# A change to a kernel

A Trainium2 kernel in raw Bass for eight cores. Each change is traced through the code before it is run; then its result is given, and at the end why.

## The inputs

From the reference program:

~~~python
kernel_name = 'mk_seq_preln_d1_jaxref_1024_0ae864'
def setup_inputs(seed: int = 0):
    np.random.seed(seed)
    _w = jnp.asarray
    def _L0_attn_setup():
        import jax, jax.numpy as jnp
        import numpy as np
        D_MODEL = 1024
        SCALE = float(np.sqrt(D_MODEL))
        key = jax.random.key(seed)
        k1, k2, k3 = jax.random.split(key, 3)
        input_data = jax.random.normal(k1, (4, 2048, D_MODEL), dtype=jnp.float32)
        qk = jax.random.normal(k2, (D_MODEL, D_MODEL), dtype=jnp.float32) / SCALE
        ov = jax.random.normal(k3, (D_MODEL, D_MODEL), dtype=jnp.float32) / SCALE
        return {'input_data': input_data, 'qk': qk, 'ov': ov}
    _L0_attn_in = _L0_attn_setup()
    def _L0_ffn_setup():
        import jax, jax.numpy as jnp
        import numpy as np
        from jax import lax
        DIM = 1024
        N_EXPERTS = 16
        TOPK = 4
        N_GROUPS = 4
        TOPK_GROUPS = 2
        ROUTE_SCALE = 1.0
        INTER = 512
        SHARED_INTER = 2 * INTER
        def _gate(x, gate_w):
            T = x.shape[0]
            logits = x @ gate_w.T
            scores = jax.nn.softmax(logits.astype(jnp.float32), axis=-1)
            original_scores = scores
            g = scores.reshape(T, N_GROUPS, N_EXPERTS // N_GROUPS)
            group_scores = g.max(axis=-1)
            _, gidx = lax.top_k(group_scores, TOPK_GROUPS)
            gmask = jnp.zeros_like(group_scores).at[jnp.arange(T)[:, None], gidx].set(1.0)
            masked = (g * gmask[..., None]).reshape(T, N_EXPERTS)
            _, indices = lax.top_k(masked, TOPK)
            weights = jnp.take_along_axis(original_scores, indices, axis=1)
            weights = weights * ROUTE_SCALE
            return (weights.astype(x.dtype), indices)
        key = jax.random.key(seed)
        ks = jax.random.split(key, 8)
        s = lambda fan_in: 1.0 / np.sqrt(fan_in)
        return {'x': jax.random.normal(ks[0], (2, 1024, DIM), dtype=jnp.float32), 'gate_w': jax.random.normal(ks[1], (N_EXPERTS, DIM), dtype=jnp.float32) * s(DIM), 'w1': jax.random.normal(ks[2], (N_EXPERTS, DIM, INTER), dtype=jnp.float32) * s(DIM), 'w2': jax.random.normal(ks[3], (N_EXPERTS, INTER, DIM), dtype=jnp.float32) * s(INTER), 'w3': jax.random.normal(ks[4], (N_EXPERTS, DIM, INTER), dtype=jnp.float32) * s(DIM), 'ws1': jax.random.normal(ks[5], (DIM, SHARED_INTER), dtype=jnp.float32) * s(DIM), 'ws2': jax.random.normal(ks[6], (SHARED_INTER, DIM), dtype=jnp.float32) * s(SHARED_INTER), 'ws3': jax.random.normal(ks[7], (DIM, SHARED_INTER), dtype=jnp.float32) * s(DIM)}
    _L0_ffn_in = _L0_ffn_setup()
    _d = {
        "L0_attn_input_data": _L0_attn_in["input_data"],
        "L0_attn_qk": _L0_attn_in["qk"],
        "L0_attn_ov": _L0_attn_in["ov"],
        "L0_ffn_gate_w": _L0_ffn_in["gate_w"],
        "L0_ffn_w1": _L0_ffn_in["w1"],
        "L0_ffn_w2": _L0_ffn_in["w2"],
        "L0_ffn_w3": _L0_ffn_in["w3"],
        "L0_ffn_ws1": _L0_ffn_in["ws1"],
        "L0_ffn_ws2": _L0_ffn_in["ws2"],
        "L0_ffn_ws3": _L0_ffn_in["ws3"],
    }
    _x0 = _d["L0_attn_input_data"]
    _d["L0_attn_input_data"] = jax.random.normal(jax.random.fold_in(jax.random.key(seed), 1), (2, 8192, 1024), dtype=_x0.dtype)
    del _x0
    return _d
~~~

## The kernel

This version passes the check below. Parts that the changes do not touch are left out, as marked.

~~~python
import contextlib
import numpy as np
import concourse.bass as bass
import concourse.mybir as mybir
from concourse.bass_utils import run_bass_kernel_spmd
F32 = mybir.dt.float32
BF16 = mybir.dt.bfloat16
I32 = mybir.dt.int32
U32 = mybir.dt.uint32
AF = mybir.ActivationFunctionType
ALU = mybir.AluOpType
AX = mybir.AxisListType
D = 1024
SEQ = 8192
NSLOT = 16
NT = NSLOT * 128
NPANEL = 8
PKT = 8
# ... lines 19 to 24 left out
NTH = NT // TCH
GT = 16 * NSLOT
TOPK = 4
NTILE = (TOPK * NT + NEXP * 127) // 128
NROW = NTILE * 128
NW = NEXP * 128
WCOL = 12288
# ... lines 32 to 38 stand in the diff
    return STREAM[i % NSTR] + i // NSTR
TAB = {}
# ... lines 41 to 45 left out
JOBS = []
for _p in range(NPANEL):
    for _m in range(2 * _p, NSLOT):
        JOBS.append((_p, _m))
FIRST = [next(j for j, (p, m) in enumerate(JOBS) if p == q) for q in range(NPANEL)] + [len(JOBS)]
NUNIT = NSLOT + NPANEL * PKT
NQ = 32
NCONV = NEXP * WCOL // CVW
UNITS = [("own", k) for k in range(4)]
for _k in range(4):
    UNITS += [("own", 4 + _k), ("key", 2 * _k), ("key", 2 * _k + 1)]
NFRONT = len(UNITS)
UNITS += [("own", _k) for _k in range(8, NSLOT)] + [("key", _k) for _k in range(PKT, NPANEL * PKT)]
# ... lines 59 to 64 left out
TURNS = [n for n in range(NUNIT) if ON_PE[n]]
TURN_DMA = [n for n in range(NUNIT) if not ON_PE[n]]
def finish_at(m):
    return FIRST[m // 2] + m % 2 if m >= 2 else 14 + m
def attention_order():
# ... lines 70 to 93 left out
    def after(j):
        for m in range(NSLOT):
# ... lines 96 to 100 left out
            elif d == 5:
                order.append(("fov", m))
    def cols_job(n):
        p = UNITS[n][1] // PKT
        return FIRST[p - 1] if p >= 2 else 0
    turn = NFRONT
    for j in range(len(JOBS)):
        order.append(("qk", j))
# ... lines 109 to 112 left out
        if j >= 2:
            order.append(("pv", j - 2))
        if 1 <= j < 9:
            order += [("q", 15 + 2 * j), ("qe", 15 + 2 * j)]
        while nu < NUNIT and UNIT_JOB[nu] <= j:
            order.append(("unit", nu))
# ... lines 119 to 124 left out
    j = len(JOBS)
    order += [("ll", j - 1), ("pt", j - 1), ("pv", j - 2)]
    after(j)
    order.append(("pv", j - 1))
# ... lines 129 to 141 stand in the diff
BANK = [use for use in ORDER if use[0] in ("tp", "ftp") or (use[0] == "q" and use[1] >= 16)]
BANK = [use for use in BANK if use[0] != "tp" or use[1] >= NFRONT]
STGB = [n % 5 if n < NFRONT else n % 3 for n in range(NUNIT)]
STGN = [STGB[:n + 1].count(STGB[n]) for n in range(NUNIT)]
STGP = [max([q for q in range(n) if STGB[q] == STGB[n]], default=-1) for n in range(NUNIT)]
QENG = ["A" if g < 16 or g % 2 == 0 else "V" for g in range(NQ)]
QA = [QENG[:g].count("A") for g in range(NQ + 1)]
QV = [QENG[:g].count("V") for g in range(NQ + 1)]
VBUF = [0, 1, 0, 1, 2, 0, 1, 2]
SUSERS = [(what, k) for what, k in ORDER if what in ("qk", "fov")]
SUIX = {use: i for i, use in enumerate(SUSERS)}
class Once:
# ... lines 154 to 156 left out
    def wait_ge(self, sem, value):
        if value > self.got.get(sem.name, 0):
            self.eng.wait_ge(sem, value)
            self.got[sem.name] = value
def _bcast(ap, inner):
    return bass.AP(ap.tensor, ap.offset, [list(ap.ap[0]), list(ap.ap[1]), [0, inner]])
def b3(a, inner):
    return a.rearrange("p (a b) -> p a b", b=inner)
def build_program():
    nc = bass.Bass("TRN2", target_bir_lowering=False)
    x_seq = nc.dram_tensor("x_seq", [SEQ, D], F32, kind="ExternalInput").ap()
    x_own = nc.dram_tensor("x_own", [NSLOT, 128, D], F32, kind="ExternalInput").ap()
# ... lines 169 to 180 left out
    with contextlib.ExitStack() as stk:
        def sem(name):
            return stk.enter_context(nc.semaphore(name))
# ... lines 184 to 195 left out
        STG2 = sb("STG2", [128, D], F32, attn)
        XOWNF = sb("XOWNF", [128, D], F32, attn)
        FT = sb("FT", [128, D], BF16, attn)
        MASKBB = sb("MASKBB", [128, 512], BF16, attn)
        def acc(m):
            return ACC[:, m * D:(m + 1) * D]
        def smc(c, n=1):
            return SM[:, c:c + n]
        def stg(n):
# ... lines 205 to 212 left out
        def lncell(n, k, count=1):
            at = [32, 40, 96, 104][n % 4] + k
            return SM[:, at:at + 1] if count == 1 else SM[:, at:at + 9:8]
        Q = sb("Q", [128, 8 * NT], BF16, attn)
# ... lines 217 to 225 left out
        PS_S = [ps("PS_SE", [128, 1024], F32, pan), ps("PS_SO", [128, 1024], F32, pan)]
# ... lines 227 to 232 left out
        consts_set, cv_done = sem("consts_set"), sem("cv_done")
        idb_in, mask_in, ovb_in = sem("idb_in"), sem("mask_in"), sem("ovb_in")
        qkb_in = [sem(f"qkb_in{i}") for i in range(4)]
        o_tp, o_ev = sem("o_tp"), sem("o_ev")
        s13_in, s2_in = [sem("s13_in0"), sem("s13_in1")], [sem("s2_in0"), sem("s2_in1")]
        x_ld = [sem(f"x_ld{i}") for i in range(5)]
        u_stat, u_scale, u_norm = sem("u_stat"), sem("u_scale"), sem("u_norm")
        xt_in = [sem(f"xt_in{i}") for i in range(8)]
        q_mm, q_evv, q_eva = sem("q_mm"), sem("q_evv"), sem("q_eva")
# ... lines 242 to 248 stand in the diff
        def kslice(buf, dch, lo, n):
            return KP[buf][:, dch * 1024 + lo: dch * 1024 + lo + n]
        def vslice(p, kt, lo, n):
# ... lines 252 to 257 stand in the diff
                return ROWS[:, (k % 4) * D:(k % 4 + 1) * D]
            return vslice(k // PKT, k % PKT, 0, 1024)
        def unit_cols(n):
            kind, k = UNITS[n]
            if kind == "own":
                at = ((k // 4) % 2) * 4096
                return b3(XLNT[:, at: at + 4096], 512)[:, :, (k % 4) * 128:(k % 4 + 1) * 128]
            kt = k % PKT
            return b3(KP[(k // PKT) % 2][:, :], 1024)[:, :, kt * 128:(kt + 1) * 128]
        def turn_out(n):
            return PSPT if n < NFRONT and n % 2 else PSTP
        def rows_free(w, k):
# ... lines 270 to 275 stand in the diff
        def q_taken(w, g):
            w.wait_ge(q_eva, QA[g])
# ... lines 278 to 280 left out
        def width(j):
            p, m = JOBS[j]
            return 512 if m == 2 * p else 1024
        def nresc(j):
            return max(j + 1 - FIRST[1], 0)
        def last_job(m):
            return FIRST[m // 2] + m % 2
# ... lines 288 to 293 left out
        def bank_free(w, use):
# ... lines 295 to 298 left out
            elif what == "q":
# ... lines 300 to 302 left out
        def cols_free(w, n):
            kind, k = UNITS[n]
            if kind == "own":
                if k >= 8:
                    w.wait_ge(q_mm, 8 * (k // 4 - 1))
            elif k >= 2 * PKT:
                w.wait_ge(qk_done, FIRST[k // PKT - 1])
        def s_free(w, k):
            if k >= 2:
# ... lines 312 to 314 left out
                else:
                    w.wait_ge(f_add, n + 1)
        def att_sync(s):
            w = Once(s)
            def transpose(n):
                w.wait_ge(u_norm, n + 1)
# ... lines 321 to 324 left out
                s.dma_start_transpose(unit_cols(n), unit_row(n)).then_inc(xt_in[i % 8], 16)
            for what, n in LOADS:
# ... lines 327 to 335 stand in the diff
                    src = x_own[k] if kind == "own" else x_seq[k * 128:(k + 1) * 128, :]
                    s.dma_start(stg(n), src).then_inc(x_ld[STGB[n]], 16)
        def att_gpsimd(g):
# ... lines 339 to 344 left out
            for q in range(4):
                cols = slice(q * 2048, (q + 1) * 2048)
                w.wait_ge(u_norm, 2 * q)
# ... lines 348 to 350 left out
            for what, k in ORDER:
# ... lines 352 to 354 left out
                elif what == "qk":
                    due += CONV_RATE[JOBS[k][0]] if k >= 2 else 0.0
                    while c < min(NCONV, int(due)):
                        w.wait_ge(qk_done, k + 1)
                        convert(g, c)
                        c += 1
                    if k == len(JOBS) - 4:
                        w.wait_ge(pv_done, FIRST[6])
                        g.dma_start(WS[0][:, 0:8192], w_img[NEXP][:, 0:8192]).then_inc(s13_in[0], 16)
                    elif k == len(JOBS) - 1:
                        w.wait_ge(u_norm, NUNIT)
                        g.dma_start(WS[0][:, 8192:WCOL], w_img[NEXP][:, 8192:WCOL]).then_inc(s2_in[0], 16)
                        w.wait_ge(qk_done, FIRST[7])
                        g.dma_start(WS[1][:, 0:8192], w_img[NEXP + 1][:, 0:8192]).then_inc(s13_in[1], 16)
        def convert(g, c):
            n, lo = c // 6, (c % 6) * CVW
            src = w_img[n][:, lo: lo + CVW]
            rows = slice(n * 128, (n + 1) * 128)
            dst = wb13[rows, lo: lo + CVW] if lo < 8192 else wb2[rows, lo - 8192: lo - 8192 + CVW]
            g.dma_start(dst, src).then_inc(cv_done, 16)
        def att_vector(v):
            w = Once(v)
            w.wait_ge(consts_set, 4)
            def unit(u):
                w.wait_ge(x_ld[STGB[u]], 16 * STGN[u])
                w.wait_ge(u_norm, u - 3)
                w.wait_ge(u_stat, 4 * u)
                v.bn_stats(BST[:, 0:6], stg(u)[:, 0:512]).then_inc(u_stat, 1)
                v.bn_stats(BST[:, 6:12], stg(u)[:, 512:1024]).then_inc(u_stat, 1)
                w.wait_ge(u_stat, 4 * u + 2)
                at = [32, 40, 96, 104][u % 4]
                v.bn_aggr(SM[:, at:at + 2], BST[:, :]).then_inc(u_stat, 1)
                w.wait_ge(u_stat, 4 * u + 3)
                v.tensor_scalar(lncell(u, NMEAN), lncell(u, MEAN), -1.0, None, ALU.mult).then_inc(u_stat, 1)
            def tp(n):
                w.wait_ge(o_tp, TURNS.index(n) + 1)
                cols_free(w, n)
                v.tensor_copy(unit_cols(n), b3(turn_out(n)[:, :], 128)).then_inc(o_ev, 1)
            def softmax(j):
                p, m = JOBS[j]
                par, ext = j % 2, width(j)
                S = PS_S[SUIX[("qk", j)] % 2]
                w.wait_ge(qk_done, j + 1)
                w.wait_ge(nm_done, j - 1)
                v.reduce_max(smc(C_NRM + par), S[:, 0:ext], axis=AX.X, negate=True).then_inc(mx_done, 1)
# ... lines 400 to 402 left out
                else:
# ... lines 404 to 409 left out
                    w.wait_ge(ex_done, FIRST[p])
                    v.tensor_add(smc(C_NM + m), smc(C_NM + m), smc(C_TMD + par)).then_inc(nm_done, 1)
            def ll(j):
                p, m = JOBS[j]
# ... lines 414 to 416 left out
                else:
                    w.wait_ge(al_done, nresc(j))
                    w.wait_ge(ll_done, FIRST[p])
                    v.scalar_tensor_tensor(smc(C_LL + m), smc(C_LL + m), smc(C_ALPHA + j % 3),
                                           smc(C_RSUM + j % 2), ALU.mult, ALU.add).then_inc(ll_done, 1)
            def pv(j):
                p, m = JOBS[j]
                w.wait_ge(pv_done, j + 1)
                if p == 0:
                    if m >= 10:
                        w.wait_ge(q_mm, NQ)
                    v.tensor_copy(acc(m), PS_PV[:, :]).then_inc(ac_done, 1)
                else:
                    w.wait_ge(ac_done, FIRST[p])
                    v.scalar_tensor_tensor(acc(m), acc(m), smc(C_ALPHA + j % 3), PS_PV[:, :],
                                           ALU.mult, ALU.add).then_inc(ac_done, 1)
            def fnorm(m):
                w.wait_ge(ll_done, last_job(m) + 1)
                w.wait_ge(f_norm, m - 1)
# ... lines 436 to 444 stand in the diff
                v.bn_stats(FST[:, 0:6], acc(m)[:, 0:512]).then_inc(f_bn, 1)
                v.bn_stats(FST[:, 6:12], acc(m)[:, 512:1024]).then_inc(f_bn, 1)
                w.wait_ge(f_bn, 3 * m + 2)
                v.bn_aggr(MV[:, 2 * m: 2 * m + 2], FST[:, :]).then_inc(f_bn, 1)
            for what, k in ORDER:
                if what == "unit":
                    unit(k)
                elif what == "te":
                    tp(k)
                elif what == "qe":
# ... lines 455 to 458 left out
                elif what == "qk":
                    softmax(k)
                elif what == "ll":
                    ll(k)
                elif what == "pv":
                    pv(k)
                elif what == "fnorm":
                    fnorm(k)
                elif what == "fov":
                    fov(k)
        def att_scalar(s):
            w = Once(s)
            w.wait_ge(consts_set, 4)
            def scales(u, count, before):
                w.wait_ge(u_stat, 4 * (u + count))
# ... lines 474 to 483 left out
            def norm(u):
# ... lines 485 to 489 left out
                elif k >= 4:
                    w.wait_ge(o_tp, UIX[("own", k - 4)] + 1)
                s.activation(unit_row(u), stg(u), AF.Identity, scale=lncell(u, RSTD),
                             bias=lncell(u, NMR)).then_inc(u_norm, 1)
# ... lines 494 to 505 left out
            def softmax(j):
                p, m = JOBS[j]
                par, ext = j % 2, width(j)
                S = PS_S[SUIX[("qk", j)] % 2]
# ... lines 510 to 525 left out
            def fnorm(m):
                w.wait_ge(ac_done, last_job(m) + 1)
                w.wait_ge(f_rl, m + 1)
                w.wait_ge(f_tp, m)
                w.wait_ge(u_norm, NFRONT)
                s.activation(FB[:, :], acc(m), AF.Identity, scale=smc(C_RL + m % 2)).then_inc(f_norm, 1)
            def ftp(m):
                w.wait_ge(f_tp, m + 1)
                w.wait_ge(f_mm, m)
                s.copy(FT[:, :], PSTP[:, :]).then_inc(f_tev, 1)
# ... lines 536 to 554 left out
        def att_tensor(t):
            w = Once(t)
            w.wait_ge(idb_in, 16)
            def tp(n):
                w.wait_ge(u_norm, n + 1)
# ... lines 560 to 567 left out
            def qproj(g):
# ... lines 569 to 576 left out
                for dch in range(8):
                    at = (sg % 2) * 4096 + dch * 512
# ... lines 579 to 581 left out
            def qk(j):
                p, m = JOBS[j]
                k = SUIX[("qk", j)]
                S = PS_S[k % 2]
# ... lines 586 to 599 left out
                ins.then_inc(qk_done, 1)
# ... lines 601 to 621 left out
            def ftp(m):
                w.wait_ge(f_norm, m + 1)
# ... lines 624 to 628 left out
            def fov(m):
# ... lines 630 to 639 left out
                ins.then_inc(f_mm, 1)
            for what, k in ORDER:
# ... lines 642 to 653 left out
                elif what == "fov":
# ... lines 655 to 665 left out
        XF = sb("XF", [128, 8 * NT], BF16)
# ... lines 667 to 670 left out
        XLO = sb("XLO", [128, 2048], BF16)
# ... lines 672 to 675 left out
        LOG = sb("LOG", [128, GT], F32)
        EXPS = sb("EXPS", [128, GT], F32)
        GSC = sb("GSC", [128, GT], F32)
        POSI = sb("POSI", [128, TOPK * NSLOT], I32)
# ... lines 680 to 686 stand in the diff
        WIXF, EI, TRIF = SCR[:, 0:2 * NTILE], SCR[:, 1280:1280 + NTILE], SCR[:, D + 128:D + 256]
        XRL = WB1[:, 6 * D:12 * D]
        HOTB, HOTJ, TOKV = WB1[:, 0:2048], WB1[:, 2048:2048 + 16 * NTILE], WB1[:, 3328:3328 + 32 * NTILE]
        GWF, POSF = SCR[:, D:D + 128], SCR[:, D:D + TOPK * NSLOT]
# ... lines 691 to 703 left out
        LOP = ps("LOP", [128, 1024], BF16, low)
# ... lines 705 to 715 left out
        NX = NTILE + NSH
        def tab(name):
            at, n = TAB[name]
# ... lines 719 to 723 left out
        def xfs(dch, m):
            at = (m // 4) * 4096 + dch * 512 + (m % 4) * 128
# ... lines 726 to 728 left out
        def xlo(lane):
            return XLO[:, lane * D:(lane + 1) * D]
# ... lines 731 to 751 left out
        gw_in, tab_in = sem("gw_in"), sem("tab_in")
        gw_split, t_const = sem("gw_split"), sem("t_const")
        t_ln, t_norm, t_split = sem("t_ln"), sem("t_norm"), sem("t_split")
        t_hi, t_hiev, t_lo, t_loev = sem("t_hi"), sem("t_hiev"), sem("t_lo"), sem("t_loev")
        g_mm, g_log = sem("g_mm"), sem("g_log")
        r_step, r_log, r_exp, r_sel = sem("r_step"), sem("r_log"), sem("r_exp"), sem("r_sel")
        r_rank, r_pos, r_wix = sem("r_rank"), sem("r_pos"), sem("r_wix")
        xn_out, sh_out = [sem(f"xn_out{i}") for i in range(6)], sem("sh_out")
        hot_b, hot_j, tokv, sort_mm, tok_set = sem("hot_b"), sem("hot_j"), sem("tokv"), sem("sort_mm"), sem("tok_set")
        s_h1, s_h3, s_silu, s_mul = sem("s_h1"), sem("s_h3"), sem("s_silu"), sem("s_mul")
        s_y, z_ev = sem("s_y"), sem("z_ev")
        x_in = [sem(f"x_in{i}") for i in range(4)]
        w13_in = [sem(f"w13_in{i}") for i in range(4)]
        w2_in = [sem(f"w2_in{i}") for i in range(4)]
        x_tp, x_ev, h1_mm, h3_mm = sem("x_tp"), sem("x_ev"), sem("h1_mm"), sem("h3_mm")
        h_silu, h_mul, a_tp, a_ev = sem("h_silu"), sem("h_mul"), sem("a_tp"), sem("a_ev")
        y_mm, y_ev0, y_ev1 = sem("y_mm"), sem("y_ev0"), sem("y_ev1")
        xs_ev, as_ev, as_mm, z_mm = sem("xs_ev"), sem("as_ev"), sem("as_mm"), sem("z_mm")
        y_out = [sem(f"y_out{i}") for i in range(4)]
# ... lines 771 to 777 stand in the diff
            s.dma_start(TRIF, tabs[:, NTAB - 128:NTAB]).then_inc(tab_in, 16)
            for m in range(NSLOT):
# ... lines 780 to 792 left out
            for m in range(NSLOT):
                s.wait_ge(c_add, TOPK * m + TOPK)
                s.wait_ge(z_ev, 2 * m + 2)
                s.dma_start(out_d[m], acc(m)).then_inc(o_out[m % 4], 16)
            for q in range(4):
                s.wait_ge(o_out[q], 16 * NSLOT // 4)
        def ffn_gpsimd(g):
            w = Once(g)
            last = g.to_reg(NW - 1)
            g.memset(ONES[:, :], 1.0).then_inc(t_const, 1)
            w.wait_ge(tab_in, 32)
            g.dma_start(WBS[1][:, 8192:WCOL], w_img[NEXP + 1][:, 8192:WCOL]).then_inc(s2_in[1], 16)
            def rows(i):
                if i == 0:
                    w.wait_ge(tok_set, 1)
                    for q in range(6):
                        w.wait_ge(xn_out[q], 16 * ((NSLOT - q + 5) // 6))
                if i >= 4:
                    w.wait_ge(x_tp, i - 3)
                    w.wait_ge(x_in[i % 4], 16 * (i // 4))
                if i >= NTILE:
                    m = NFS + i - NTILE
                    g.dma_start(xin(i), xn_d[m * 128:(m + 1) * 128, :]).then_inc(x_in[i % 4], 16)
                    return
                j = tile_of(i)
                g.indirect_dma_start(xin(i), None, xn_d,
                                     bass.IndirectOffsetOnAxis(ap=TOK[:, j:j + 1], axis=0)).then_inc(x_in[i % 4], 16)
            def weights(i, name):
# ... lines 821 to 824 left out
                if i == 0:
                    w.wait_ge(s_h3, NHB)
# ... lines 827 to 829 left out
                elif i < 4:
                    w.wait_ge(s_h3, NHB) if name == "w13" else w.wait_ge(s_y, 2 * NFS)
# ... lines 832 to 845 left out
                ix = bass.IndirectOffsetOnAxis(ap=WIX[:, j:j + 1], axis=0)
# ... lines 847 to 855 left out
            for i in range(4):
                rows(i)
# ... lines 858 to 862 left out
            for i in range(NTILE):
                rows(i + 4)
# ... lines 865 to 868 left out
            rows(NTILE + 4)
            for q in range(4):
                w.wait_ge(y_out[q], 16 * ((NTILE - q + 3) // 4))
# ... lines 872 to 879 stand in the diff
                                     bass.IndirectOffsetOnAxis(ap=POSI[:, k * NSLOT + m:k * NSLOT + m + 1], axis=0)).then_inc(g_in[n % NG], 16)
        def ffn_vector(v):
# ... lines 882 to 884 left out
            v.tensor_copy(GW[:, 0:128], GWF).then_inc(gw_split, 1)
            w.wait_ge(gw_split, 1)
            v.tensor_sub(GW[:, 128:256], GWF, GW[:, 0:128]).then_inc(gw_split, 1)
# ... lines 888 to 890 left out
            v.tensor_copy(TRIB[:, :], TRIF).then_inc(t_const, 1)
            def split(m):
# ... lines 893 to 896 left out
                v.tensor_copy(xrow(m), scr(lane)).then_inc(t_split, 1)
# ... lines 898 to 903 stand in the diff
                              YP[:, (m % 2) * 512:(m % 2) * 512 + 16]).then_inc(g_log, 1)
            def mul(k):
                w.wait_ge(s_silu, k + 1)
                w.wait_ge(s_h3, k + 1)
                w.wait_ge(s_y, 8 * (k // 8 - 1))
                v.tensor_mul(APR[k // 8][:, (k % 8) * 512:(k % 8 + 1) * 512], sil(k),
                             H3[k % 2][:, :]).then_inc(s_mul, 1)
            c_done = 0
            def zadd(tt):
                for h in range(2):
                    if tt < NFS:
                        w.wait_ge(s_y, 2 * tt + h + 1)
                    else:
                        w.wait_ge(z_mm, 2 * (tt - NFS) + h + 1)
                    v.tensor_add(acc(tt)[:, h * 512:(h + 1) * 512], acc(tt)[:, h * 512:(h + 1) * 512],
                                 YP[:, h * 512:(h + 1) * 512]).then_inc(z_ev, 1)
            split(0)
# ... lines 921 to 930 stand in the diff
                nonlocal n
                i.then_inc(r_step, 1)
                n += 1
                w.wait_ge(r_step, n)
            rmax, rsum = ROWM[:, 0:NSLOT], ROWM[:, NSLOT:2 * NSLOT]
            w.wait_ge(g_log, NSLOT)
            step(v.reduce_max(rmax, b3(LOG[:, :], 16), axis=AX.X, negate=True))
            v.tensor_tensor(b3(LOG[:, :], 16), b3(LOG[:, :], 16), _bcast(rmax, 16), ALU.add).then_inc(r_log, 1)
            w.wait_ge(r_exp, 1)
            step(v.reduce_sum(rsum, b3(EXPS[:, :], 16), axis=AX.X))
# ... lines 941 to 947 stand in the diff
            wa4, wc4 = (spread(x, (16, NSLOT), (4, 4), (1, 4)) for x in (WA, WC))
# ... lines 949 to 951 left out
            step(v.tensor_tensor(WA, WA, WC, ALU.add))
# ... lines 953 to 978 stand in the diff
            step(v.reduce_sum(TE, b3(WA, 16), axis=AX.X))
# ... lines 980 to 986 stand in the diff
            step(v.reduce_sum(EI, b3(PROD[:, 0:16 * NTILE], 16), axis=AX.X))
# ... lines 988 to 991 left out
            step(i)
# ... lines 993 to 1000 stand in the diff
            step(v.tensor_tensor(b3(PROD[:, 0:TOPK * GT], GT), b3(ONEHOT[:, :], GT),
                                 spread(WC, (0, TOPK), (1, GT)), ALU.mult))
            step(v.reduce_sum(POSF, b3(PROD[:, 0:TOPK * GT], 16), axis=AX.X))
# ... lines 1004 to 1006 left out
            step(v.tensor_copy(JTF, JT))
# ... lines 1008 to 1015 stand in the diff
                v.tensor_tensor(b3(four(HOTB, m, 512), 128), spread(tab("i128"), (0, TOPK), (1, 128)),
                                spread(PMF[:, m:m + 1], (NSLOT, TOPK), (0, 128)), ALU.is_equal).then_inc(hot_b, 1)
                v.tensor_tensor(b3(four(HOTJ, m, 4 * NTILE), NTILE), spread(tab("i128"), (0, TOPK), (1, NTILE)),
                                spread(JTF[:, m:m + 1], (NSLOT, TOPK), (0, NTILE)), ALU.is_equal).then_inc(hot_j, 1)
# ... lines 1020 to 1037 stand in the diff
                v.tensor_copy(two(XT, i, 1024), XTP[:, :]).then_inc(x_ev, 1)
            def combine(upto):
                nonlocal c_done
                while c_done < min(upto, TOPK * NSLOT):
                    n = c_done
                    m, k = n // TOPK, n % TOPK
                    w.wait_ge(g_in[n % NG], 16 * (n // NG + 1))
                    w.wait_ge(z_ev, 2 * NFS if m < NFS else 2 * m + 2)
                    w.wait_ge(c_add, n)
                    v.scalar_tensor_tensor(acc(m), gbuf(n), CK[:, k * NSLOT + m:k * NSLOT + m + 1], acc(m),
                                           ALU.mult, ALU.add).then_inc(c_add, 1)
                    c_done += 1
            xev(0)
            for i in range(NIT + 1):
# ... lines 1052 to 1064 left out
                    w.wait_ge(y_out[(i - 1) % 4], 16 * ((i - 1) // 4))
                    v.tensor_copy(ys(i - 1)[:, 0:512], YP[:, 0:512]).then_inc(y_ev0, 1)
# ... lines 1067 to 1073 stand in the diff
            rstd = smc(C_RSTD, NSLOT)
            nmr = smc(C_NMR, NSLOT)
            s.activation(rstd, MV[:, 1:2 * NSLOT:2], AF.Ln, bias=CONST[:, 2:3]).then_inc(t_ln, 1)
            w.wait_ge(t_ln, 1)
            s.activation(rstd, rstd, AF.Exp, scale=CONST[:, 1:2]).then_inc(t_ln, 1)
            w.wait_ge(t_ln, 3)
# ... lines 1080 to 1087 stand in the diff
                at = (m // 4) * 4096
# ... lines 1089 to 1096 stand in the diff
                s.activation(sil(k), H1[k % 2][:, :], AF.Silu).then_inc(s_silu, 1)
            norm(0)
            for m in range(NSLOT):
# ... lines 1100 to 1107 stand in the diff
                w.wait_ge(hot_j, m + 1)
                w.wait_ge(sort_mm, m - 3)
                w.wait_ge(tab_in, 32)
# ... lines 1111 to 1117 stand in the diff
            def x_evict(q):
                w.wait_ge(x_tp, q + 1)
                w.wait_ge(h3_mm, last_item(q - 2) + 1)
                s.copy(two(XT, q, 1024), XTP[:, :]).then_inc(xs_ev, 1)
            for i in range(NIT + 1):
                if i > NTILE:
# ... lines 1124 to 1128 left out
                    s.copy(two(AT, i - 1, 512), ATP[:, :]).then_inc(as_ev, 1)
                if i < NIT:
                    w.wait_ge(h1_mm, i + 1)
                    w.wait_ge(h_mul, i - 1)
                    w.wait_ge(s_mul, NHB)
                    s.activation(sil(i), H1[i % 2][:, :], AF.Silu).then_inc(h_silu, 1)
                if 1 <= i <= NTILE:
                    w.wait_ge(y_mm, 2 * (i - 1) + 2)
                    w.wait_ge(y_out[(i - 1) % 4], 16 * ((i - 1) // 4))
                    s.copy(ys(i - 1)[:, 512:1024], YP[:, 512:1024]).then_inc(y_ev1, 1)
                if i + 1 < NIT and i + 1 >= NTILE and (i + 1 - NTILE) % 2 == 0:
                    x_evict(x_of(i + 1))
        def ffn_tensor(t):
            w = Once(t)
            w.wait_ge(gw_split, 2)
            def tp(m):
# ... lines 1145 to 1152 left out
                w.wait_ge(t_loev, m)
# ... lines 1154 to 1156 left out
                i.then_inc(t_lo, 1)
            def logits(m):
                lane = m % 2
                w.wait_ge(t_hiev, m + 1)
                w.wait_ge(t_loev, m + 1)
# ... lines 1162 to 1171 left out
            def shared_up(k):
                g, b = k // 8, k % 8
                half, ich = b // 4, b % 4
                w.wait_ge(s13_in[half], 16)
                w.wait_ge(t_hiev, 4 * g + 4)
                w.wait_ge(s_silu, k - 1)
                w.wait_ge(s_mul, k - 1)
                for ps_h, mm, off in ((H1[k % 2], s_h1, 0), (H3[k % 2], s_h3, 4096)):
                    for dch in range(8):
                        lo = off + dch * 512 + ich * 128
                        at = g * 4096 + dch * 512
                        i = t.matmul(ps_h[:, :], WBS[half][:, lo: lo + 128], XF[:, at: at + 512],
                                     start=(dch == 0), stop=(dch == 7))
                    i.then_inc(mm, 1)
            def shared_down(tt):
                g, q = tt // 4, tt % 4
                w.wait_ge(g_log, NSLOT)
                w.wait_ge(s_mul, 8 * g + 8)
                w.wait_ge(s2_in[0], 16)
                w.wait_ge(s2_in[1], 16)
                for h in range(2):
                    w.wait_ge(z_ev, 2 * (tt - 1) + h + 1)
                    for b in range(8):
                        lo = 8192 + (b % 4) * 1024 + h * 512
                        at = b * 512 + q * 128
                        i = t.matmul(YP[:, h * 512:(h + 1) * 512], APR[g][:, at: at + 128],
                                     WBS[b // 4][:, lo: lo + 512], start=(b == 0), stop=(b == 7))
                    i.then_inc(s_y, 1)
            def ranks():
                w.wait_ge(r_sel, 1)
                w.wait_ge(t_const, 2)
                w.wait_ge(t_loev, NSLOT)
                t.matmul(RANK[:, 0:GT], TRIB[:, :], SELB[:, :], start=True, stop=False)
                for m in range(NSLOT - 1):
                    t.matmul(RANK[:, (m + 1) * 16:GT], ONES[:, :],
                             spread(SELB[:, m * 16:m * 16 + 1], (0, NSLOT - 1 - m), (1, 16)),
                             start=False, stop=(m == NSLOT - 2))
                for m in range(NSLOT):
                    i = t.matmul(RANK[:, GT:GT + 16], ONES[:, :], SELB[:, m * 16:(m + 1) * 16],
                                 start=(m == 0), stop=(m == NSLOT - 1))
                i.then_inc(r_rank, 1)
            for m in range(NSLOT):
# ... lines 1214 to 1221 stand in the diff
                w.wait_ge(tokv, 2 * m + 2)
                for k in range(TOPK):
                    i = t.matmul(SORT, four(HOTB, m, 512)[:, k * 128:(k + 1) * 128],
# ... lines 1225 to 1241 stand in the diff
                w.wait_ge(xs_ev, i - NTILE)
                for dch in range(8):
# ... lines 1244 to 1255 left out
            def up(i):
# ... lines 1257 to 1260 left out
                w.wait_ge(s_silu, NHB)
                w.wait_ge(s_mul, NHB)
# ... lines 1263 to 1270 left out
            def z_down(i):
# ... lines 1272 to 1275 left out
                for h in range(2):
                    if half == 0:
                        w.wait_ge(y_ev1 if h else y_ev0, NTILE)
                        w.wait_ge(z_ev, 2 * (NFS + s - 1) + h + 1)
# ... lines 1280 to 1288 left out
            def down(i):
                w.wait_ge(a_ev, i + 1)
                w.wait_ge(w2_in[i % 4], 16 * (i // 4 + 1))
                w.wait_ge(z_ev, 2 * NFS)
# ... lines 1293 to 1327 left out
def kernel(L0_attn_input_data, L0_attn_qk, L0_attn_ov, L0_ffn_gate_w,
# ... lines 1329 to 1349 left out
    def put(name, rows):
        at, n = TAB[name]
# ... lines 1352 to 1378 left out
~~~

## The check

Each version is built for the chip and then run in the instruction-level simulator with its race detector on. The run must end, and the outputs must be finite and agree with the reference within bounds. A version can fail by a data race, a semaphore race, a deadlock, NaN or inf, wrong values, a read of memory that it has not written, or a refusal by the build. The simulator fills memory that was never written with NaN and refuses most reads of bytes that still belong to an earlier tile.

## Change 1, to the kernel above

~~~diff
--- before.py
+++ after.py
@@ -32,7 +32,7 @@
 CVW = 2048
 FAR = 65536.0
 NSTR = 4
-NFS = 8
+NFS = 4
 NSH = NSLOT - NFS
 STREAM = [sum((NTILE - q + NSTR - 1) // NSTR for q in range(r)) for r in range(NSTR)]
 def tile_of(i):
@@ -129,13 +129,18 @@
     for d in range(1, 6):
         after(j + d)
     return order
+OWN_IN = ["x", "q0", "x", "q0", "x", "q0", "x", "x", "x", "q8", "x", "q8", "q10", "x", "q8", "stg"]
+OWN_TURN = [OWN_IN[:m + 1].count(OWN_IN[m]) for m in range(NSLOT)]
+OWN_PREV = [max([q for q in range(m) if OWN_IN[q] == OWN_IN[m]], default=-1) for m in range(NSLOT)]
 def load_order():
     events = [((UNIT_JOB[n - 3] + 0.6 if n >= NFRONT + 3 else -2, 0, n), "load") for n in range(NUNIT)]
     for n in TURN_DMA:
         kind, k = UNITS[n]
         free = FIRST[k // PKT - 1] if kind == "key" and k >= 2 * PKT else 0
         events.append(((max(UNIT_JOB[n] + 0.5, free), 1, n), "turn"))
-    events += [((finish_at(m) + 4.2, 2, m), "own") for m in range(NSLOT)]
+    for m in range(NSLOT):
+        free = finish_at(OWN_PREV[m]) + 5.3 if OWN_PREV[m] >= 0 else 0
+        events.append(((max(free, min(finish_at(m) + 1.2, len(JOBS) - 3.5 + 0.5 * (m - 13))), 2, m), "own"))
     return [(what, at[2]) for at, what in sorted(events)]
 ORDER = attention_order()
 LOADS = load_order()
@@ -242,7 +247,8 @@
         qk_done, mx_done, nm_step, nm_done = sem("qk_done"), sem("mx_done"), sem("nm_step"), sem("nm_done")
         al_done, ex_done, ll_done = sem("al_done"), sem("ex_done"), sem("ll_done")
         pt_done, pt_ev, pv_done, ac_done = sem("pt_done"), sem("pt_ev"), sem("pv_done"), sem("ac_done")
-        f_in, f_rl, f_norm, f_mm, f_add = sem("f_in"), sem("f_rl"), sem("f_norm"), sem("f_mm"), sem("f_add")
+        f_rl, f_norm, f_mm, f_add = sem("f_rl"), sem("f_norm"), sem("f_mm"), sem("f_add")
+        f_in = {buf: sem(f"f_in_{buf}") for buf in ("x", "q0", "q8", "q10", "stg")}
         f_bn, f_tp, f_tev = sem("f_bn"), sem("f_tp"), sem("f_tev")
         def qsl(dch, lo, n):
             return Q[:, dch * NT + lo: dch * NT + lo + n]
@@ -252,6 +258,13 @@
             if VBUF[p] == 2:
                 return Q[:, kt * NT + lo: kt * NT + lo + n]
             return VP[VBUF[p]][:, kt * 1024 + lo: kt * 1024 + lo + n]
+        def own_row(m):
+            if OWN_IN[m] == "x":
+                return b3(XOWNF[:, :], 128)
+            if OWN_IN[m] == "stg":
+                return b3(STG2[:, :], 128)
+            at = int(OWN_IN[m][1:]) * 64
+            return b3(Q[:, :].bitcast(F32), NT // 2)[:, :, at:at + 128]
         def unit_row(n):
             kind, k = UNITS[n]
             if kind == "own":
@@ -270,6 +283,7 @@
             p = k // PKT
             if VBUF[p] == 2 and p < 6:
                 w.wait_ge(qk_done, FIRST[3] + 2)
+                w.wait_ge(f_add, 6)
             elif p >= 2:
                 last = max(q for q in range(p) if VBUF[q] == VBUF[p])
                 w.wait_ge(pv_done, FIRST[last + 1])
@@ -327,9 +341,17 @@
                 if what == "turn":
                     transpose(n)
                 elif what == "own":
-                    w.wait_ge(f_add, n)
                     w.wait_ge(u_norm, NFRONT)
-                    s.dma_start(XOWNF[:, :], x_own[n]).then_inc(f_in, 16)
+                    w.wait_ge(f_add, OWN_PREV[n] + 1)
+                    if OWN_IN[n] == "q0":
+                        w.wait_ge(qk_done, 2)
+                    elif OWN_IN[n] == "q8":
+                        w.wait_ge(qk_done, FIRST[5])
+                    elif OWN_IN[n] == "q10":
+                        w.wait_ge(qk_done, FIRST[6])
+                    elif OWN_IN[n] == "stg":
+                        w.wait_ge(u_norm, NUNIT)
+                    s.dma_start(own_row(n), b3(x_own[n], 128)).then_inc(f_in[OWN_IN[n]], 16)
                 else:
                     kind, k = UNITS[n]
                     w.wait_ge(u_norm, STGP[n] + 1)
@@ -436,9 +458,9 @@
                 v.reciprocal(smc(C_RL + m % 2), smc(C_LL + m)).then_inc(f_rl, 1)
             def fov(m):
                 S = PS_S[SUIX[("fov", m)] % 2]
-                w.wait_ge(f_in, 16 * (m + 1))
+                w.wait_ge(f_in[OWN_IN[m]], 16 * OWN_TURN[m])
                 w.wait_ge(f_mm, m + 1)
-                v.tensor_add(acc(m), XOWNF[:, :], S[:, :]).then_inc(f_add, 1)
+                v.tensor_add(b3(acc(m), 128), own_row(m), b3(S[:, :], 128)).then_inc(f_add, 1)
                 w.wait_ge(f_add, m + 1)
                 w.wait_ge(f_bn, 3 * m)
                 w.wait_ge(u_stat, 4 * NUNIT if m >= 14 else 0)
@@ -680,7 +702,7 @@
         TOK = sb("TOK", [128, NTILE], I32)
         CK = sb("CK", [128, TOPK * NSLOT], F32)
         WIX = sb("WIX", [128, NTILE], I32)
-        MS, SELF, ONEHOT, SELB = LOG, EXPS, XLO[:, 0:TOPK * GT], XLO[:, 1024:1024 + GT]
+        MS, SELF2, ONEHOT, SELB = LOG, EXPS[:, :].bitcast(BF16), XLO[:, 0:TOPK * GT], XLO[:, 1024:1024 + GT]
         SMALL = XLO[:, 1280:2048].bitcast(F32)
         GMAX, GSEL = SMALL[:, 0:64], SMALL[:, 64:128]
         ROWM, EXPT = SMALL[:, 128:160], SMALL[:, 160:224]
@@ -771,7 +793,6 @@
         g_in, c_add = [sem(f"g_in{i}") for i in range(NG)], sem("c_add")
         o_out = [sem(f"o_out{i}") for i in range(4)]
         NHB = 2 * NFS
-        EARLY = 4
         def ffn_sync(s):
             s.dma_start(GWF, gwt_img).then_inc(gw_in, 16)
             s.dma_start(TABS[:, :], tabs[:, 0:NTAB - 128]).then_inc(tab_in, 16)
@@ -872,8 +893,8 @@
             w.wait_ge(y_mm, 2 * NTILE)
             for n in range(TOPK * NSLOT):
                 m, k = n // TOPK, n % TOPK
-                if n in (6, 12, 18):
-                    rows(NTILE + 5 + (n - 6) // 6)
+                if n >= 18 and n % 5 == 3 and NTILE + 5 + (n - 18) // 5 < NX:
+                    rows(NTILE + 5 + (n - 18) // 5)
                 w.wait_ge(c_add, n - NG + 1)
                 w.wait_ge(g_in[n % NG], 16 * (n // NG))
                 g.indirect_dma_start(gbuf(n), None, ys_d,
@@ -898,6 +919,9 @@
                 w.wait_ge(t_split, 2 * m + 1)
                 w.wait_ge(g_mm, m - 1)
                 v.tensor_sub(xlo(lane), scr(lane), xrow(m)).then_inc(t_split, 1)
+            def lo_evict(m):
+                w.wait_ge(t_lo, m + 1)
+                v.tensor_copy(xlo(m % 2), LOP[:, :]).then_inc(t_loev, 1)
             def take_logits(m):
                 w.wait_ge(g_mm, m + 1)
                 v.tensor_copy(LOG[:, m * 16:(m + 1) * 16],
@@ -921,10 +945,9 @@
             for m in range(NSLOT):
                 if m + 1 < NSLOT:
                     split(m + 1)
+                lo_evict(m)
                 if m >= 1:
                     take_logits(m - 1)
-                if m >= NSLOT - EARLY:
-                    mul(m - (NSLOT - EARLY))
             take_logits(NSLOT - 1)
             n = 0
             def step(i):
@@ -941,7 +964,7 @@
             step(v.reciprocal(rsum, rsum))
             step(v.tensor_tensor(b3(GSC[:, :], 16), b3(EXPS[:, :], 16), _bcast(rsum, 16), ALU.mult))
             step(v.reduce_max(GMAX[:, :], b3(GSC[:, :], 4), axis=AX.X))
-            mul(4)
+            mul(0)
             mine = spread(GMAX[:, 0:1], (4, NSLOT), (1, 4), (0, 4))
             other = spread(GMAX[:, 0:1], (4, NSLOT), (0, 4), (1, 4))
             before = spread(tab("lt4"), (0, NSLOT), (4, 4), (1, 4))
@@ -953,26 +976,26 @@
             step(v.reduce_sum(GSEL[:, :], b3(WA, 4), axis=AX.X))
             step(v.tensor_scalar(GSEL[:, :], GSEL[:, :], 2.0, None, ALU.is_lt))
             step(v.tensor_tensor(b3(MS[:, :], 4), b3(GSC[:, :], 4), _bcast(GSEL[:, :], 4), ALU.mult))
-            mul(5)
+            mul(1)
             for m in range(NSLOT):
                 i = v.max(TOP8[:, m * 8:(m + 1) * 8], MS[:, m * 16:(m + 1) * 16])
             step(i)
-            mul(6)
+            mul(2)
             for m in range(NSLOT):
                 i = v.max_index(IDX8[:, m * 8:(m + 1) * 8], TOP8[:, m * 8:(m + 1) * 8],
                                 MS[:, m * 16:(m + 1) * 16])
             step(i)
             step(v.tensor_copy(IDXF, IDX8))
-            mul(7)
+            mul(3)
             for k in range(TOPK):
                 i = v.tensor_tensor(b3(ONEHOT[:, k * GT:(k + 1) * GT], 16),
                                     spread(tab("i128"), (0, NSLOT), (1, 16)),
                                     spread(IDXF[:, k:k + 1], (8, NSLOT), (0, 16)), ALU.is_equal)
             step(i)
-            mul(8)
-            step(v.reduce_sum(SELF[:, :], ONEHOT[:, :].rearrange("p (k x) -> p x k", k=TOPK), axis=AX.X))
-            v.tensor_copy(SELB[:, :], SELF[:, :]).then_inc(r_sel, 1)
-            mul(9)
+            mul(4)
+            step(v.tensor_add(SELF2, ONEHOT[:, 0:2 * GT], ONEHOT[:, 2 * GT:4 * GT]))
+            v.tensor_add(SELB[:, :], SELF2[:, 0:GT], SELF2[:, GT:2 * GT]).then_inc(r_sel, 1)
+            mul(5)
             w.wait_ge(r_rank, 1)
             step(v.tensor_copy(TOT, RANK[:, GT:GT + 16]))
             step(v.tensor_tensor(b3(WA, 16), _bcast(TOT, 16), spread(tab("j16"), (0, 16), (1, 16)), ALU.is_gt))
@@ -980,7 +1003,7 @@
             step(v.tensor_tensor(b3(WA, 16), b3(tab("lt16"), 16), spread(TE, (0, 16), (1, 16)), ALU.mult))
             step(v.reduce_sum(START, b3(WA, 16), axis=AX.X))
             step(v.tensor_tensor(END, START, TE, ALU.add))
-            mul(10)
+            mul(6)
             wrow, wsame = WIXF[:, 0:NTILE], WIXF[:, NTILE:2 * NTILE]
             step(v.tensor_tensor(b3(PROD[:, 0:16 * NTILE], 16), spread(END, (0, NTILE), (1, 16)),
                                  spread(tab("i128"), (1, NTILE), (0, 16)), ALU.is_le))
@@ -993,8 +1016,7 @@
             step(v.scalar_tensor_tensor(wrow[:, 1:NTILE], wsame[:, 1:NTILE], FAR, wrow[:, 1:NTILE],
                                         ALU.mult, ALU.add))
             v.tensor_copy(WIX[:, :], wrow).then_inc(r_wix, 1)
-            mul(11)
-            mul(12)
+            mul(7)
             w.wait_ge(r_wix, 1)
             step(v.scalar_tensor_tensor(b3(WC, 16), spread(START, (0, NSLOT), (1, 16)), 128.0,
                                         b3(RANK[:, 0:GT], 16), ALU.mult, ALU.add))
@@ -1008,8 +1030,6 @@
             step(v.tensor_copy(PMF, PM))
             step(v.scalar_tensor_tensor(POSF, PMF, float(NTILE), JTF, ALU.mult, ALU.add))
             v.tensor_copy(POSI[:, :], POSF).then_inc(r_pos, 1)
-            for k in range(13, NHB):
-                mul(k)
             def hot(m):
                 w.wait_ge(sort_mm, m - 3)
                 w.wait_ge(tokv, 2 * (m - 3))
@@ -1020,18 +1040,19 @@
             w.wait_ge(r_step, n)
             for m in range(NSLOT):
                 hot(m)
-                if m % 4 == 3:
-                    zadd(m // 4)
+                if m == 5:
+                    zadd(0)
             w.wait_ge(sort_mm, NSLOT)
             step(v.tensor_scalar(TOKF, SORT[:, NTILE:2 * NTILE], 128.0, None, ALU.mult))
             step(v.tensor_tensor(TOKF, TOKF, SORT[:, 0:NTILE], ALU.add))
             v.tensor_copy(TOK[:, :], TOKF).then_inc(tok_set, 1)
+            zadd(1)
             w.wait_ge(r_pos, 1)
             step(v.tensor_tensor(b3(PROD[:, 0:TOPK * GT], GT), b3(ONEHOT[:, :], GT),
                                  spread(GSC[:, 0:1], (0, TOPK), (1, GT)), ALU.mult))
             step(v.reduce_sum(CK[:, :], b3(PROD[:, 0:TOPK * GT], 16), axis=AX.X))
-            for tt in range(4, NFS):
-                zadd(tt)
+            zadd(2)
+            zadd(3)
             def xev(i):
                 w.wait_ge(x_tp, i + 1)
                 w.wait_ge(h3_mm, i - 1)
@@ -1067,7 +1088,7 @@
                 elif i > NTILE and (i - NTILE) % 2 == 0:
                     zadd(NFS + (i - NTILE) // 2 - 1)
                 if i >= NTILE + 5:
-                    combine(3 * (i - NTILE - 4))
+                    combine(min(3 * (i - NTILE - 4), TOPK * (NFS + (i - NTILE) // 2)))
             combine(TOPK * NSLOT)
         def ffn_scalar(s):
             w = Once(s)
@@ -1080,8 +1101,9 @@
             def norm(m):
                 lane = m % 2
                 w.wait_ge(t_split, 2 * (m - 1))
-                w.wait_ge(gw_split, 2)
-                w.wait_ge(t_const, 2)
+                if m >= 1:
+                    w.wait_ge(gw_split, 2)
+                    w.wait_ge(t_const, 2)
                 s.activation(scr(lane), acc(m), AF.Identity, scale=rstd[:, m:m + 1],
                              bias=nmr[:, m:m + 1]).then_inc(t_norm, 1)
             def evac(m):
@@ -1089,8 +1111,6 @@
                 w.wait_ge(t_hi, m + 1)
                 s.copy(b3(XF[:, at:at + 4096], 512)[:, :, (m % 4) * 128:(m % 4 + 1) * 128],
                        b3(XTP[:, :], 128)).then_inc(t_hiev, 1)
-                w.wait_ge(t_lo, m + 1)
-                s.copy(xlo(m % 2), LOP[:, :]).then_inc(t_loev, 1)
             def silu(k):
                 w.wait_ge(s_h1, k + 1)
                 w.wait_ge(s_mul, k - 1)
@@ -1100,8 +1120,6 @@
                 if m + 1 < NSLOT:
                     norm(m + 1)
                 evac(m)
-                if m >= NSLOT - EARLY:
-                    silu(m - (NSLOT - EARLY))
             w.wait_ge(r_log, 1)
             s.activation(EXPS[:, :], LOG[:, :], AF.Exp).then_inc(r_exp, 1)
             def token_values(m):
@@ -1111,7 +1129,7 @@
                 src, dst = four(HOTJ, m, 4 * NTILE), b3(four(TOKV, m, 8 * NTILE), 2 * NTILE)
                 s.activation(dst[:, :, 0:NTILE], b3(src, NTILE), AF.Identity, scale=tab("p")).then_inc(tokv, 1)
                 s.activation(dst[:, :, NTILE:2 * NTILE], b3(src, NTILE), AF.Identity, scale=float(m)).then_inc(tokv, 1)
-            for k in range(EARLY, NHB):
+            for k in range(NHB):
                 silu(k)
             for m in range(NSLOT):
                 token_values(m)
@@ -1214,8 +1232,6 @@
                 tp(m)
                 if m >= 1:
                     logits(m - 1)
-                if m >= NSLOT - EARLY:
-                    shared_up(m - (NSLOT - EARLY))
             logits(NSLOT - 1)
             def sort(m):
                 w.wait_ge(hot_b, m + 1)
@@ -1225,17 +1241,18 @@
                                  four(TOKV, m, 8 * NTILE)[:, k * 2 * NTILE:(k + 1) * 2 * NTILE],
                                  start=(m == 0 and k == 0), stop=(m == NSLOT - 1 and k == TOPK - 1))
                 i.then_inc(sort_mm, 1)
-            for k in range(EARLY, 10):
+            for k in range(6):
                 shared_up(k)
             ranks()
-            for k in range(10, NHB):
+            for k in range(6, NHB):
                 shared_up(k)
+            shared_down(0)
             for m in range(NSLOT):
-                if m % 4 == 0:
-                    shared_down(m // 4)
                 sort(m)
-            for tt in range(4, NFS):
-                shared_down(tt)
+                if m == 7:
+                    shared_down(1)
+            shared_down(2)
+            shared_down(3)
             def tp_x(i):
                 w.wait_ge(x_in[i % 4], 16 * (i // 4 + 1))
                 w.wait_ge(x_ev, min(i, NTILE))
~~~

### Trace

1. Hunks in order.
 - `NFS` 8→4, so `NSH`=12, `NHB`=8 and `NX`=NTILE+12.
 - `OWN_IN`/`OWN_TURN`/`OWN_PREV` and new SP event times for the own-row loads.
 - `f_in` becomes five semaphores; `own_row` places rows in XOWNF, STG2 or Q.
 - `rows_free` gains `f_add` 6; the SP own branch gets new waits; `fov` adds three-dimensional views.
 - `SELF2` is a bf16 view of EXPS.
 - GpSimd row prefetch moves to n=18,23,...; `lo_evict` moves from ScalarE to VectorE; `EARLY` goes; `mul`, `silu`, `shared_up`, `shared_down` and `zadd` are re-placed; `combine` is capped; `norm(0)` loses two waits.

2. Numbers for the attention part. Panel job counts are 16, 14, 12, 10, 8, 6, 4, 2, so FIRST = 0, 16, 30, 42, 52, 60, 66, 70, 72. `finish_at(m)` for m>=2 is FIRST[m//2]+m%2: slot 8 is 52, slot 9 is 53, slot 12 is 66, slot 15 is 71.

3. Addresses in Q. The f32 view is [128, 8, 1024] with 128 columns from `at`. q0 covers bf16 columns 0..255 of each chunk (slots 0,1), q8 covers 1024..1279 (slots 8,9), q10 covers 1280..1535 (slots 10,11). Is Q still read there? Slots 0,1 have only jobs 0,1, and q0 waits `qk_done` 2. Slots 8,9 end at jobs 52,53, and q8 waits 60. Slots 10,11 end at 61, and q10 waits 66. Panel 4 rows (`VBUF`=2) overwrite columns 0..1023, including q0, but `w.wait_ge(f_add, 6)` covers q0's last reader, m=5. Panel 7 comes later still. No overlap is left.

4. Per-buffer semaphores. Buffer x takes m=0,2,4,6,7,8,10,13; q0 takes 1,3,5; q8 takes 9,11,14. A reload waits `f_add` at OWN_PREV+1, and that `fov` had waited for the earlier 16, so no increment can stand in for another. STG2 is taken after `u_norm` NUNIT, once all staging reads are done. `fov` has one PSUM operand and matching [128,8,128] views, which is legal.

5. SP order, since the queue's waits are in program order. Event times are m=0: 15.2, 1: 16.2, 2: 19.3, 3: 20.3, 4: 31.2, 5: 32.2, 6: 43.2, 7: 47.3 and 8: 53.2. For m=9, OWN_PREV is -1, so free=0 and the event is min(53+1.2, 66.5)=54.2. For m=10, 11, 12, 13, 14, 15 they are 61.2, 62.2, 67.2, 68.2, 69, 69.5. m=12 waits `qk_done` 66 at 67.2, which is consistent. The odd one is m=9: placed at 54.2, it waits `w.wait_ge(qk_done, FIRST[5])`, that is 60, so qk(59) must finish first.

6. What sits behind m=9 on SP? Unit loads have time `UNIT_JOB[n - 3] + 0.6`. Any unit n with UNIT_JOB[n-3]>=54 has its load at 54.6 or later, behind the blocked wait. Does qk(59) need such a unit? VectorE's `unit(u)` does `w.wait_ge(x_ld[STGB[u]], 16 * STGN[u])` in ORDER. If UNIT_JOB[u]<=57, that stands before softmax(58) in VectorE's stream.

7. Does qk(59) need softmax(58)? `PS_S` has two buffers, taken by SUIX parity. `fov` is appended at d==5, so fov(9) is in iteration 58: qk(58), fov(9), qk(59). qk(59) thus reuses the buffer of qk(58), whose scores must be consumed first; the `s_free` body is partly left out, but the buffer's reuse requires it. softmax(58) sits behind `unit(u)`. The cycle would be SP m=9 → qk(59) → softmax(58) → unit(u) → its load → SP m=9.

8. Does such a unit exist? UNIT_JOB itself is left out, so bounds are taken. Panel 4 rows wait `qk_done` 44 and are needed by job 52. Panel 6 rows use VBUF 1 and wait `pv_done` 52, so they cannot precede about iteration 53, and are needed by 66. Panel 7 rows wait `pv_done` 60 and are needed by 70. Panels 4 to 7 are 32 units within about jobs 44 to 69, more than one a job on average. Four units in jobs 54..57 suffice: u-3 at 54 gives load time 54.6 > 54.2, and u at 57 blocks VectorE. A pace of one a job meets this exactly. Only a lull there would escape it. The earlier placement, finish+4.2=57.2 with a wait for fov(8), had no such forward wait.

9. `lo_evict`. VectorE runs split(m+1), lo_evict(m), take_logits(m-1). split(m+1) needs `g_mm` m, from logits(m-1), which follows tp(m); tp(m) needs `t_loev` m, given by lo_evict(m-1) one trip earlier. m=0, 7 and 15 all proceed. lo_evict(m) waits `t_lo`, after the transposes read xlo. No cycle arises.

10. `norm(0)`: GWF and TRIF occupy SCR from D upwards, the second half; the waits remain for m>=1. The `scr` definition is left out, but lane 1 is the natural half. SELF2 is 512 bf16 in EXPS's 256 f32; sums up to 4 are exact, and `step` waits before the second add.

11. Shared experts. shared_up(5) needs `s_mul` 4, given by mul(3); ranks needs `r_sel`, after mul(4); shared_up(7) needs `s_mul` 6, given by mul(5). shared_down(1), after sort(7), needs `z_ev` 2 from zadd(0) at m=5, whose `s_y` 2 comes from shared_down(0) before the sorts. shared_down(2) needs zadd(1), placed after the sort wait. These chains close.

12. GpSimd rows: n=18,23,...,48 gives NTILE+5..NTILE+11, and n=53 would be NTILE+12, which is excluded. The row at n=18 needs gathers up to 17, hence combines up to 18-NG; NG is left out. The `combine` cap, 16+2d against 3(d-4), binds only above d=28, so it is harmless.

13. Weighing: values, addresses and the second half close on the printed lines. The first fault met would be the attention-phase cycle of steps 5 to 8, a SP wait for qk(59) placed at 54.2 ahead of unit loads that lead to qk(59). It depends on UNIT_JOB, whose bounds make a dense stretch at 54..57 likely. The forecast is a deadlock; if it is escaped, the riskiest access is the q0 row against panel 4's rows, closed by `f_add` 6.

Verdict before the run: it deadlocks (chance of passing: 36 in 100).

### Result

The version deadlocked.

~~~text
DeadlockException: Deadlock detected!
simulate(): machine quiescent with 5 timeline(s) still parked — deadlock:
  Core 0: PE waits for DVE, DVE waits for SP, SP waits for PE.
  Core 0: PE is stuck at I-7119 (EventSemaphore, just before kernel.py:648): o_ev (Sem110) is 55 and must be >= 56. DVE I-1909 (TensorCopy, kernel.py:414) would add 1, but comes 19 instructions after I-1890, where DVE is stuck; 8 more instructions would add to it.
  Core 0: DVE is stuck at I-1890 (EventSemaphore, just before kernel.py:404): x_ld1 (Sem116) is 304 and must be >= 320. SP I-199 (DMACopy, kernel.py:359) would add 16, but comes 3 instructions after I-196, where SP is stuck; 5 more instructions would add to it.
  Core 0: SP is stuck at I-196 (EventSemaphore, just before kernel.py:354): qk_done (Sem134) is 58 and must be >= 60. PE I-7144 (Matmult, kernel.py:619) would add 1, but comes 25 instructions after I-7119, where PE is stuck; 13 more instructions would add to it.
  Core 0: PL is stuck at I-411 (EventSemaphore, just before kernel.py:396): qk_done (Sem134) is 58 and must be >= 59. PE I-7144 (Matmult, kernel.py:619) would add 1, but comes 25 instructions after I-7119, where PE is stuck; 13 more instructions would add to it.
  Core 0: ACT is stuck at I-3364 (EventSemaphore, just before kernel.py:496): u_stat (Sem120) is 256 and must be >= 260. DVE I-1893 (BNStats, kernel.py:404) would add 1, but comes 3 instructions after I-1890, where DVE is stuck; 63 more instructions would add to it.
~~~

## Trying a fix

Steps 5 to 8 found it: SP I-196 is slot 9's wait for `qk_done` 60, ahead of the load for `x_ld1` 320; DVE withholds `o_ev` 56 and PE stops at 58. Slots 8 and 9 end with qk(53), so `FIRST[4] + 2` = 54 suffices, without moving the load.

~~~diff
--- before.py
+++ after.py
@@ -347,5 +347,5 @@
                         w.wait_ge(qk_done, 2)
                     elif OWN_IN[n] == "q8":
-                        w.wait_ge(qk_done, FIRST[5])
+                        w.wait_ge(qk_done, FIRST[4] + 2)
                     elif OWN_IN[n] == "q10":
                         w.wait_ge(qk_done, FIRST[6])
~~~

The load at 54.2 now waits for qk(53), which precedes it in the schedule, so SP can go on to the unit loads. Columns 1024 to 1279 of each chunk have no later Q reader, and panel rows stop at 1023. The `q10` wait for 66 stands at 67.2 and looks backwards. Remaining risks are slot 15's wait for `u_norm` 80 at 69.5, if a unit load sorts behind it, and a second-half fault that the deadlock hid. Chance of passing: 80 in 100.

The patched version passed the check.

The run confirms that the circle is gone and that the detector reports no race on the earlier reuse of `q8`; the patched version was not run on a chip. It cures the fault, keeps slot 9's early load at 54.2 and gives up nothing of the change. The analogous `q10` wait for 66 could be 62, since slot 11's last score job is 61, but that is slack and no fault.

## Why change 1 failed

Rule, from the code: SP takes its waits in program order, so a wait holds back every load behind it, and its count must be one that the kernel can reach without those loads. Before the change, row 9 stood at 53 + 4.2 = 57.2 and waited only for the `f_add` of slot 8 and for `NFRONT`. A chip would hang too: the waits are real semaphore waits, and the Trainium skill's page on debugging hangs lists unsatisfiable waits as a cause.

The trace in hindsight. The forecast of a deadlock was right. Step 5 decided it, and steps 6 and 8 saw that a unit load would stand behind the wait.

One link of step 7 is not the one that closed the circle: "qk(59) → softmax(58) → unit(u)". PE stopped before qk(58), on a count owed by a DVE copy behind `unit(64)`; score-buffer reuse was not reached. That step rested on the left-out `s_free` and `after` bodies, and step 8 on the left-out `UNIT_JOB`; the result shows that such a unit exists, unit 64.

Step 12's "binds only above d=28" is false: for odd d the cap is 14+2d, so d=27 gives 69 against 68. `NIT` is left out, but the printed `zadd(NFS + (i - NTILE) // 2 - 1)` reaches the last row, 15, at d=24, so d should stop short of 27 and the cap should never bind.

The patched version's pass bears out steps 9 to 11 in that their chains close in the simulator.

To carry over. When a load is moved earlier in a static DMA queue order, compare the job number of its slot with every count it waits for; a wait for a later job holds back the loads behind it that this job may need.
